# A change to a kernel

A Trainium2 kernel in Tile. Each change is traced through the code before it is run; then its result is given, and at the end why.

## The inputs

The reference program's inputs, by name, type and shape:

~~~text
x: float32 [3125, 256]
src: int32 [53125]
dst: int32 [53125]
L0_gnn_W1: float32 [256, 256]
L0_gnn_b1: float32 [256]
L0_gnn_W2: float32 [256, 256]
L0_gnn_b2: float32 [256]
L0_ffn_Wr: float32 [256, 8]
L0_ffn_br: float32 [8]
L0_ffn_ln_g: float32 [8, 256]
L0_ffn_ln_b: float32 [8, 256]
L0_ffn_W1: float32 [8, 256, 1024]
L0_ffn_b1: float32 [8, 1024]
L0_ffn_W2: float32 [8, 1024, 256]
L0_ffn_b2: float32 [8, 256]
L1_gnn_W: float32 [8, 256, 32]
L1_gnn_a: float32 [8, 160]
L1_ffn_gate_w: float32 [256, 16]
L1_ffn_gate_b: float32 [16]
L1_ffn_w1: float32 [16, 256, 512]
L1_ffn_b1: float32 [16, 512]
L1_ffn_w2: float32 [16, 512, 256]
L1_ffn_b2: float32 [16, 256]
L1_ffn_gamma: float32 [256]
L1_ffn_beta: float32 [256]
~~~

## The kernel

This version passes the check below. Parts that the changes do not touch are left out, as marked.

~~~python
from contextlib import ExitStack, contextmanager
import concourse.bass as bass
import concourse.tile as tile
from concourse import mybir
from concourse._compat import with_exitstack
F32 = mybir.dt.float32
BF16 = mybir.dt.bfloat16
F16 = mybir.dt.float16
I32 = mybir.dt.int32
AF = mybir.ActivationFunctionType
OP = mybir.AluOpType
AX = mybir.AxisListType
PSUM = bass.MemoryType.PSUM
DRAM = bass.MemoryType.DRAM
DVE = mybir.EngineType.DVE
# ... lines 16 to 18 left out
N = 3125
D = 256
P = 125
NB = N // P
E = 53125
EC = E // P
ES = 96
TE = 128
T = 464
HEADS = 8
# ... lines 29 to 31 left out
TG = T // 4
# ... lines 33 to 37 left out
US = 128
@contextmanager
def in_order(tc, engines):
    traced = tc.nc.cur_bb.bb.instructions
    n = len(traced)
    yield
    last = {}
    for ins in traced[n:]:
        if ins.engine in engines:
            if ins.engine in last:
                tc.add_manual_dep(ins, last[ins.engine], mybir.DependencyInfo(
                    mybir.DependencyClass.NoSync, mybir.DependencyReason.DATA), reason="order")
            last[ins.engine] = ins.name
# ... lines 51 to 79 left out
):
    nc = tc.nc
    V = nc.vector
    const = ctx.enter_context(tc.tile_pool(name="const", bufs=1))
    dram = ctx.enter_context(tc.tile_pool(name="dram", bufs=1, space=DRAM))
    small = ctx.enter_context(tc.tile_pool(name="small", bufs=4))
    edges = ExitStack()
    epool = edges.enter_context(tc.tile_pool(name="edges", bufs=1))
    srci = epool.tile([P, EC], I32)
    nc.sync.dma_start(srci, src.rearrange("(p c) -> p c", c=EC))
    dsti = epool.tile([P, EC], I32)
    nc.sync.dma_start(dsti, dst.rearrange("(p c) -> p c", c=EC))
    xa = const.tile([P, NB, D], F32)
    diff = const.tile([128, 128], F32)
    nc.gpsimd.iota(diff, pattern=[[1, 128]], base=0, channel_multiplier=-1,
                   allow_small_or_imprecise_dtypes=True)
    ident = const.tile([128, 128], F32)
    V.tensor_scalar(ident, diff, 0.0, None, op0=OP.is_equal)
    identb = const.tile([128, 128], BF16)
    V.tensor_scalar(identb, diff, 0.0, None, op0=OP.is_equal)
    row = const.tile([128, T2], F32)
    nc.gpsimd.iota(row, pattern=[[1, T2]], base=0, channel_multiplier=0,
                   allow_small_or_imprecise_dtypes=True)
    pcol = const.tile([128, 1], F32)
    nc.gpsimd.iota(pcol, pattern=[[0, 1]], base=0, channel_multiplier=1,
                   allow_small_or_imprecise_dtypes=True)
    minus_row = const.tile([128, 1], F32)
    V.tensor_scalar(minus_row, pcol, -1.0, -1.0, op0=OP.mult, op1=OP.add)
    one = const.tile([128, 1], F32)
    V.memset(one, 1.0)
    eps_t = const.tile([128, 1], F32)
    V.memset(eps_t, EPS)
    def spread(pool, name, src_ap, width, parts=P):
        t = pool.tile([parts, width], F32, name=name)
        nc.sync.dma_start(t, bass.AP(tensor=src_ap.tensor, offset=src_ap.offset,
                                     ap=[[0, parts], [1, width]]))
        return t
    routers = {}
    for n, wr, br in ((8, f0_wr, f0_br), (16, f1_wr, f1_br)):
        wrt = const.tile([128, 2, n], F32, name=f"wrt{n}")
        nc.sync.dma_start(wrt, wr.rearrange("(k p) e -> p k e", p=128))
        routers[n] = wrt, spread(const, f"brt{n}", br, n)
    def layernorm(o, i, on_act=False):
# ... lines 123 to 128 left out
        nc.scalar.activation(sd, mv[:, :, 1], AF.Sqrt, bias=eps_t[:P])
        rs = small.tile([P, NB], F32, name="rs", bufs=1)
        V.reciprocal(rs, sd)
        if on_act:
            off = small.tile([P, NB], F32, name="off", bufs=1)
            V.scalar_tensor_tensor(off, mv[:, :, 0], -1.0, rs, op0=OP.mult, op1=OP.mult)
            for b in range(NB):
                nc.scalar.activation(o[:, b], i[:, b], AF.Identity, bias=off[:, b:b + 1],
                                     scale=rs[:, b:b + 1])
            return
        for b in range(NB):
            V.tensor_scalar(o[:, b], i[:, b], mv[:, b, 0:1], rs[:, b:b + 1],
                            op0=OP.subtract, op1=OP.mult)
# ... lines 142 to 147 left out
    def scales(src, b0, twice=False):
# ... lines 149 to 154 left out
        nc.scalar.activation(sd, mv[:, :, 1], AF.Sqrt, bias=eps_t[:P])
        rs = small.tile([P, GB], F32, name="rs_g", bufs=NB // GB)
        V.reciprocal(rs, sd)
        if twice:
# ... lines 159 to 162 left out
            nc.scalar.activation(sd, var, AF.Sqrt, bias=eps_t[:P])
# ... lines 164 to 169 left out
    didx = epool.tile([TE, T], I32)
    blk = epool.tile([1, T], I32)
# ... lines 172 to 174 left out
    didx2 = const.tile([TE, T2], I32)
    loc2 = const.tile([TE, T2], F32)
    blk2 = const.tile([1, NP], I32)
    loc_dram = dram.tile([T2, TE], F16)
    pen_dram = dram.tile([T2, TE], BF16)
    goes_on = const.tile([128, 2], F32)
    on_row = const.tile([HEADS, NP], F32)
    alone_row = const.tile([HEADS, NP], F32)
    def gnn0_nodes(table, dpool, work, psum):
        w = dpool.tile([128, 2, 2 * D], F32)
        nc.sync.dma_start(w, g0_w.rearrange("(k p) o -> p k o", p=128))
        bias = spread(dpool, "bias", g0_b1, D)
        bias2 = spread(dpool, "bias2", g0_b2, D)
        x_v = x.rearrange("(b p) d -> p b d", p=P)
        for b0 in range(0, NB, GB):
            for lo, hi in ((0, 112), (112, P)):
                nc.sync.dma_start(xa[lo:hi, b0:b0 + GB], x_v[lo:hi, b0:b0 + GB])
        V.tensor_add(bias, bias, bias2)
# ... lines 193 to 195 left out
        for b0 in range(0, NB, GB):
            rs, off, _ = scales(xa, b0)
            xn = work.tile([P, GB, D], F32, name="xn")
            for i in range(GB):
                nc.scalar.activation(xn[:, i], xa[:, b0 + i], AF.Identity, bias=off[:, i:i + 1],
                                     scale=rs[:, i:i + 1])
            nc.gpsimd.tensor_add(xa[:, b0:b0 + GB], xa[:, b0:b0 + GB],
                                 bias[:, None, :].to_broadcast([P, GB, D]))
# ... lines 204 to 219 left out
    with tc.tile_pool(name="order", bufs=1) as pool, \
            tc.tile_pool(name="orderw", bufs=8) as work, \
            tc.tile_pool(name="order_ps", bufs=1, space=PSUM) as psum, \
            tc.tile_pool(name="g0d", bufs=1) as dpool, \
            tc.tile_pool(name="g0dw", bufs=2) as nwork, \
            tc.tile_pool(name="g0dps", bufs=2, space=PSUM) as npsum:
        spill = dram.tile([TE * T, 1], I32, name="spill")
        nothing = pool.tile([TE, T], I32)
# ... lines 228 to 230 left out
        V.tensor_copy(iota, row[:P, :T])
        srcf = pool.tile([P, EC], F32)
        V.tensor_copy(srcf, srci)
        quo_i = pool.tile([P, EC], I32)
# ... lines 235 to 238 left out
        V.scalar_tensor_tensor(rest, quo, -float(P), srcf, op0=OP.mult, op1=OP.add)
        neg = pool.tile([P, EC], F32)
        V.tensor_scalar(neg, rest, 0.0, None, op0=OP.is_lt)
        V.tensor_sub(quo, quo, neg)
        V.scalar_tensor_tensor(rest, neg, float(P), rest, op0=OP.mult, op1=OP.add)
        part_i = pool.tile([P, EC], I32)
        V.tensor_single_scalar(part_i, dsti, 9, op=OP.arith_shift_right)
        val = pool.tile([P, 2, EC], F32)
        V.tensor_scalar(rest, rest, 8.0, 8.0, op0=OP.mult, op1=OP.add)
        V.tensor_add(val[:, 0], rest, part_i)
        V.tensor_single_scalar(part_i, dsti, 511, op=OP.bitwise_and)
        V.tensor_copy(val[:, 1], part_i)
        packed = pool.tile([P, ES], I32)
        V.scalar_tensor_tensor(packed, val[:, 0, EC - ES:], 512.0, val[:, 1, EC - ES:],
                               op0=OP.mult, op1=OP.add)
        V.reciprocal(rest, val[:, 0])
        V.tensor_mul(val[:, 1], val[:, 1], rest)
        with in_order(tc, (PE,)):
# ... lines 257 to 259 left out
            for k in range(NB):
                V.tensor_scalar(inb[:, k], quo, float(k), None, op0=OP.is_equal)
# ... lines 262 to 270 left out
            V.tensor_scalar(before, diff[:P, :P], 0.0, None, op0=OP.is_gt)
# ... lines 272 to 279 left out
            tiles_i = pool.tile([128, NB], I32)
            V.tensor_copy(total, p_total)
            V.tensor_scalar(tiles_i, total, float(2 * TE - 1), None, op0=OP.add)
            V.tensor_single_scalar(tiles_i, tiles_i, 8, op=OP.arith_shift_right)
            tiles_f = pool.tile([128, NB], F32)
            V.tensor_scalar(tiles_f, tiles_i, 2.0, None, op0=OP.mult)
            ends = pool.tile([128, NB], F32)
            V.tensor_tensor_scan(ends, tiles_f, tiles_f, 0.0, op0=OP.add, op1=OP.max)
            begin = pool.tile([P, NB], F32)
            V.tensor_sub(begin, ends[:P], tiles_f[:P])
            V.tensor_scalar(begin, begin, float(TE), -1.0, op0=OP.mult, op1=OP.add)
            V.tensor_add(begin, begin, from_here)
            V.tensor_sub(begin[:, 1:], begin[:, 1:], cnt[:, :NB - 1, EC - 1])
            p_col = psum.tile([NB, 1], F32, name="p_small")
            nc.tensor.matmul(p_col, per, ones[:, 0:1], start=True, stop=True)
            col_i = pool.tile([NB, 1], I32)
            V.tensor_scalar(col_i, p_col, float(2 * TE - 1), None, op0=OP.add)
            V.tensor_single_scalar(col_i, col_i, 8, op=OP.arith_shift_right)
# ... lines 298 to 300 left out
            V.tensor_scalar(upto, diff[:NB, :NB], 0.0, None, op0=OP.is_ge)
# ... lines 302 to 305 left out
            past = pool.tile([NB - 1, T], F32)
            V.tensor_scalar(past, row[:NB - 1, :T], ends_c[:NB - 1], None, op0=OP.is_ge)
            p_blk = psum.tile([TE, T], F32, name="p_small")
            nc.tensor.matmul(p_blk, ones[:NB - 1], past, start=True, stop=True)
# ... lines 310 to 312 left out
            for q in range(4):
                nc.tensor.matmul(p_bc[:, q:q + 1], past[:, q * TG:(q + 1) * TG], ones[:NB - 1, 0:1],
# ... lines 315 to 317 left out
            for k in range(NB):
                V.scalar_tensor_tensor(cnt[:, k], cnt[:, k], begin[:, k:k + 1], inb[:, k],
                                       op0=OP.add, op1=OP.mult)
                nc.tensor.matmul(p_pos, ident[:P, :P], cnt[:, k], start=(k == 0), stop=(k == NB - 1))
            pos_i = pool.tile([P, EC], I32)
            V.tensor_copy(pos_i, p_pos)
            in_tile_i = pool.tile([P, EC], I32)
            V.tensor_single_scalar(in_tile_i, pos_i, TE - 1, op=OP.bitwise_and)
            in_tile = pool.tile([P, EC], F32)
            V.tensor_copy(in_tile, in_tile_i)
            V.tensor_single_scalar(pos_i, pos_i, 7, op=OP.arith_shift_right)
            at_tile = pool.tile([P, EC], F32)
            V.tensor_copy(at_tile, pos_i)
            to_place = pool.tile([P, ES], I32)
            V.scalar_tensor_tensor(to_place, in_tile[:, EC - ES:], float(T), at_tile[:, EC - ES:],
# ... lines 333 to 342 left out
            for c in range(EC - ES):
                here = work.tile([P, 2, TE], F16)
                V.tensor_scalar(here[:, 0], iota[:, :TE], in_tile[:, c:c + 1],
                                val[:, 0, c:c + 1], op0=OP.is_equal, op1=OP.mult)
                nc.scalar.activation(here[:, 1], here[:, 0], AF.Copy, scale=val[:, 1, c:c + 1])
                there = work.tile([P, T], F16)
                V.tensor_scalar(there, iota, at_tile[:, c:c + 1], None, op0=OP.is_equal)
# ... lines 350 to 354 left out
        spilled = pool.tile([TE, T], I32)
# ... lines 356 to 360 left out
        V.scalar_tensor_tensor(code, p_val[0], 512.0, spilled, op0=OP.mult, op1=OP.add)
        code_i = pool.tile([TE, T], I32)
        V.tensor_add(code_i, code, p_val[1])
        loc_i = pool.tile([TE, T], I32)
        V.tensor_single_scalar(loc_i, code_i, 12, op=OP.arith_shift_right)
        V.tensor_scalar(loc, loc_i, -1.0, None, op0=OP.add)
        V.tensor_single_scalar(didx, code_i, 4095, op=OP.bitwise_and)
    def block_of(t):
        return nc.values_load(blk[0:1, t:t + 1], engines=[DVE], min_val=0, max_val=NB - 1,
                              skip_runtime_bounds_check_because="a sum of NB - 1 comparisons")
    def sources(pool, t0, g):
        s = pool.tile([TE, g, P], F32, name="s")
        V.tensor_tensor(s, loc[:, t0:t0 + g, None].to_broadcast([TE, g, P]),
                        row[:, None, :P].to_broadcast([TE, g, P]), op=OP.is_equal)
# ... lines 375 to 381 left out
    def whole(pool, o, i, shape, name):
        a = pool.tile(shape, I32, name=f"{name}a")
        V.tensor_copy(a, i)
        c = pool.tile(shape, I32, name=f"{name}c")
        V.tensor_single_scalar(c, a, TE - 1, op=OP.bitwise_and)
        V.tensor_single_scalar(a, a, 7, op=OP.arith_shift_right)
        V.tensor_copy(o[0], a)
        V.tensor_copy(o[1], c)
    def sort(pool, work, psum, pair_step):
# ... lines 391 to 405 left out
        prior = [pool.tile([TG, T], F16, name=f"prior{q}") for q in range(4)]
        pairs_i = pool.tile([128, NB], I32, name="pairs_i")
        pairs = pool.tile([128, NB], F32, name="pairs")
        begin = pool.tile([128, NB], F32, name="begin2")
# ... lines 410 to 412 left out
        def constants():
            V.tensor_scalar(not_before, diff, 0.0, -1.0, op0=OP.is_le, op1=OP.mult)
            V.tensor_scalar(upto, diff, 0.0, None, op0=OP.is_ge)
            V.memset(ones, 1.0)
            V.tensor_scalar(ident1, diff, 0.0, None, op0=OP.is_equal)
# ... lines 418 to 420 left out
            V.tensor_copy(iota, row)
            V.tensor_scalar(target, didx, -float(N // 2), None, op0=OP.add)
            V.tensor_scalar(nowhere, loc, 0.0, float(TE * 512), op0=OP.is_lt, op1=OP.mult)
            yield
            for q in range(4):
                at = small.tile([TG, 1], F32, name="at", bufs=2)
                V.tensor_scalar(at, pcol[:TG], float(q * TG), None, op0=OP.add)
                V.tensor_scalar(same[q], blk_row[:TG], blk_col[:, q:q + 1], None, op0=OP.is_equal)
                V.scalar_tensor_tensor(prior[q], row[:TG, :T], at, same[q], op0=OP.is_gt,
                                       op1=OP.mult)
                yield
            V.tensor_scalar(pairs_i, total, float(2 * TE - 1), None, op0=OP.add)
            V.tensor_single_scalar(pairs_i, pairs_i, 8, op=OP.arith_shift_right)
            V.tensor_copy(pairs, pairs_i)
            V.tensor_tensor_scan(begin, pairs, pairs, 0.0, op0=OP.add, op1=OP.max)
            V.tensor_sub(begin, begin, pairs)
            V.tensor_scalar(begin, begin, float(2 * TE), None, op0=OP.mult)
            yield
            V.tensor_tensor(mine, blk_col[:, :, None].to_broadcast([TG, 4, NB]),
                            row[:TG, None, :NB].to_broadcast([TG, 4, NB]), op=OP.is_equal)
            V.tensor_mul(at_begin, mine, begin[:TG, None, :].to_broadcast([TG, 4, NB]))
            V.tensor_reduce(base, at_begin, AX.X, OP.add)
            yield
        def flags_act(t0, n):
            s = work.tile([TE, n, P], F16, name=f"s_act{n}")
            for j in range(n):
                nc.scalar.activation(s[:, j], row[:, :P], AF.Abs,
                                     bias=minus_loc[:, t0 + j:t0 + j + 1])
                yield s
            nc.scalar.activation(s, s, AF.Relu, scale=-1.0, bias=one)
            yield s
        def flags(t0):
            s = work.tile([TE, G, P], F16, name="s16", bufs=4)
            V.tensor_tensor(s, loc[:, t0:t0 + G, None].to_broadcast([TE, G, P]),
                            row[:, None, :P].to_broadcast([TE, G, P]), op=OP.is_equal)
# ... lines 456 to 490 left out
        for picks, o in ((same, p_all), (prior, p_prior)):
# ... lines 492 to 515 left out
        def known():
# ... lines 517 to 526 left out
            V.tensor_mul(pick, begin[:NB], ident[:NB, :NB])
            from_b = pool.tile([NB, 1], F32, name="from_b")
            V.tensor_reduce(from_b, pick, AX.X, OP.add)
# ... lines 530 to 533 left out
            V.tensor_scalar(none, start, own, float(TE * 512), op0=OP.is_ge, op1=OP.mult)
# ... lines 535 to 543 left out
            for k in range(NB + 1):
                if last:
                    nc.tensor.matmul(p_begins, *last, start=(k == 1), stop=(k == NB))
                if k < NB:
                    here = work.tile([P, TE], F16, name="here_n")
                    V.tensor_scalar(here, iota[:P, :TE], cols[:, 1, k:k + 1], None,
                                    op0=OP.is_equal)
                    there = work.tile([P, T2], F16, name="there")
                    V.tensor_scalar(there, iota[:P], cols[:, 0, k:k + 1], None, op0=OP.is_equal)
# ... lines 553 to 558 left out
            past = pool.tile([NB, T2], F16, name="past2")
            V.tensor_scalar(past, row[:NB], tile_b, None, op0=OP.is_ge)
            yield
            p_blk = psum.tile([TE, T2], F32, name="p_known")
            nc.tensor.matmul(p_blk, ones[:NB], past, start=True, stop=True)
# ... lines 564 to 570 left out
            V.tensor_scalar(is_b, blkr[:NB], pcol[:NB], end_b, op0=OP.is_equal, op1=OP.mult)
            ones32 = pool.tile([NB, TE], F32, name="ones32")
            V.memset(ones32, 1.0)
            place = pool.tile([TE, T2], F32, name="place")
            nc.gpsimd.iota(place, pattern=[[TE, T2]], base=0, channel_multiplier=1,
# ... lines 576 to 581 left out
            V.tensor_tensor(valid, place, p_end, op=OP.is_lt)
            pen = pool.tile([TE, T2], F32, name="pen")
            V.tensor_tensor(pen, place, p_end, op=OP.is_equal)
# ... lines 585 to 588 left out
            V.tensor_scalar(pen, pen, 0.0, -BIG, op0=OP.is_gt, op1=OP.mult)
# ... lines 590 to 597 left out
            V.tensor_tensor(keep[:, 1:], blkr[:, 1:], blkr[:, :T2 - 1], op=OP.is_equal)
# ... lines 599 to 607 left out
            V.scalar_tensor_tensor(on, before, 0.0, valid, op0=OP.is_equal, op1=OP.mult)
            V.tensor_mul(in_block, in_block, valid)
            V.scalar_tensor_tensor(loc2, on, float(P + 1), in_block, op0=OP.mult, op1=OP.max)
            yield
            source = pool.tile([TE, T2], F32, name="source")
            V.scalar_tensor_tensor(source, blkr, float(P), in_block, op0=OP.mult, op1=OP.add)
# ... lines 614 to 616 left out
            V.tensor_copy(first_row, ident[:, 0:1].to_broadcast([TE, 128]))
# ... lines 618 to 623 left out
            V.tensor_tensor(src_p[:, :NP - 1], src_p[:, :NP - 1],
                            p_next[:, 1:, None].to_broadcast([TE, NP - 1, 2]), op=OP.is_equal)
# ... lines 626 to 628 left out
            V.scalar_tensor_tensor(loc2, source, float(P + 2), loc2, op0=OP.mult, op1=OP.max)
# ... lines 630 to 639 left out
            for i, e in enumerate((0, TE - 1)):
                V.tensor_copy(edge_row[:, i], ident[:, e:e + 1].to_broadcast([TE, HEADS]))
# ... lines 642 to 675 left out
        def alike(k):
            st = st_of[k]
            p_like = psum.tile([TE, 4, TE], F32, name="p_like")
            nc.tensor.matmul(p_like, ident1, not_before[:, None, :].to_broadcast([TE, 4, TE]),
# ... lines 680 to 683 left out
        def liked(k):
            like_of[k] = work.tile([TE, 4, TE], F16, name="like")
            nc.scalar.activation(like_of[k], p_like_of.pop(k), AF.Relu)
# ... lines 687 to 699 left out
        def places(b):
# ... lines 701 to 703 left out
            pos = work.tile([TE, n], F32, name="pos2")
            V.scalar_tensor_tensor(pos, o[:, :, 0], float(TE), nowhere[:, t0:t0 + n],
                                   op0=OP.mult, op1=OP.add)
            V.tensor_add(pos, pos, o[:, :, 1])
            parts = work.tile([TE, 2, n], F32, name="parts2")
            whole(work, [parts[:, 0], parts[:, 1]], pos, [TE, n], "pos2")
            ready.extend((t0 + i, i, parts) for i in range(n))
        def place_flags(t, i, parts):
            here = work.tile([TE, TE], F16, name="here2", bufs=6)
            V.tensor_scalar(here, iota[:, :TE], parts[:, 1, i:i + 1], None, op0=OP.is_equal)
            there = work.tile([TE, T2], F16, name="there2", bufs=6)
            V.tensor_scalar(there, iota, parts[:, 0, i:i + 1], target[:, t:t + 1],
                            op0=OP.is_equal, op1=OP.mult)
# ... lines 717 to 756 left out
        V.tensor_scalar(didx2, p_target, float(N // 2), None, op0=OP.add)
    def gnn0():
        with tc.tile_pool(name="g0", bufs=1) as pool, tc.tile_pool(name="g0w", bufs=3) as work, \
                tc.tile_pool(name="so", bufs=1) as so_pool, tc.tile_pool(name="sow", bufs=3) as so_work:
# ... lines 761 to 763 left out
            with tc.tile_pool(name="g0ps", bufs=3, space=PSUM) as psum, \
                    tc.tile_pool(name="sops", bufs=1, space=PSUM) as so_psum:
                gz_of, s_of, part_of, at = {}, {}, {}, {}
# ... lines 767 to 770 left out
                def add(p):
                    to_acc = acc[:, bass.ds(at.pop(p) * ZW, ZW)]
                    V.tensor_add(to_acc, to_acc, part_of.pop(p))
                def pair_step(p):
# ... lines 775 to 789 left out
                    at[p] = block_of(2 * p)
                    if p % 4 == 1 and 2 * p + 6 < T:
                        s_of[(2 * p + 6) // G] = sources(work, 2 * p + 6, G)
                with in_order(tc, (PE, DVE, ACT)):
# ... lines 794 to 806 left out
    def gnn1_consts(pool):
# ... lines 808 to 812 left out
        with tc.tile_pool(name="g1d", bufs=1) as dpool:
            a = spread(dpool, "a", g1_a, 5 * D, parts=128)
            nc.sync.dma_start(a_col, g1_a[3 * D:].rearrange("(a k p) -> p a k", k=2, p=128))
            head = dpool.tile([128, 1], F32)
            V.tensor_scalar(head, pcol, 32.0, None, op0=OP.is_ge)
            for edge in (64.0, 96.0):
                V.scalar_tensor_tensor(head, pcol, edge, head, op0=OP.is_ge, op1=OP.add)
            V.tensor_scalar(a_col[:, 1], a_col[:, 1], -0.5, None, op0=OP.mult)
            for k in range(2):
                for i in range(TC // 2):
                    V.tensor_scalar(to_head[:, i, k, 32 * i:32 * i + HEADS], row[:, :HEADS],
                                    head, None, op0=OP.is_equal)
# ... lines 825 to 830 left out
            for k in range(2):
                for i in range(2):
                    wc = dpool.tile([128, D], F32)
                    V.tensor_mul(wc, w[:, k, :D], c12[:, i])
                    V.tensor_reduce(w[:, k, D + i * HEADS:D + (i + 1) * HEADS],
                                    wc.rearrange("p (h d) -> p h d", d=HD), AX.X, OP.add)
        return to_head, a_col, w, half5
    def gnn1(consts, both, puts):
# ... lines 839 to 842 left out
        with tc.tile_pool(name="g1", bufs=1) as pool:
# ... lines 844 to 850 left out
            with tc.tile_pool(name="g1y", bufs=1) as ypool, \
                    tc.tile_pool(name="g1dw", bufs=3) as work, \
                    tc.tile_pool(name="g1dps", bufs=3, space=PSUM) as psum:
                tview = table.rearrange("(b p) f -> p b f", p=P)
                for b0, y in zip(range(0, NB, GB), results(ypool, both, puts)):
# ... lines 856 to 859 left out
                    for i in range(GB):
                        nc.scalar.activation(xn[:, i], xa[:, b0 + i], AF.Identity,
                                             bias=off[:, i:i + 1], scale=rs[:, i:i + 1])
# ... lines 863 to 870 left out
                    nc.gpsimd.tensor_mul(sq, sq, half5[:P, None, :].to_broadcast([P, GB, D]))
                    s5 = work.tile([P, GB, HEADS], F32)
                    V.tensor_reduce(s5.rearrange("p b h -> p (b h)"),
                                    sq.rearrange("p b (h d) -> p (b h) d", d=HD), AX.X, OP.add)
# ... lines 875 to 877 left out
                    for lo, hi in ((0, 112), (112, P)):
                        nc.sync.dma_start(tview[lo:hi, group, :D], hp[lo:hi, group, :D])
                        nc.sync.dma_start(tview[lo:hi, group, D:], hp[lo:hi, group, HW:])
            with tc.tile_pool(name="g1g", bufs=3) as gpool, \
                    tc.tile_pool(name="g1w", bufs=2) as work, \
                    tc.tile_pool(name="g1u", bufs=4) as upool, \
                    tc.tile_pool(name="g1pg", bufs=1, space=PSUM) as ps_g, \
                    tc.tile_pool(name="g1pt", bufs=2, space=PSUM) as ps_t, \
                    tc.tile_pool(name="g1ps", bufs=1, space=PSUM) as ps_s, \
                    tc.tile_pool(name="g1pp", bufs=2, space=PSUM) as ps_p:
# ... lines 888 to 897 left out
                def begin(c):
# ... lines 899 to 913 left out
                def distances(c):
                    k = chunks[c]
                    k["st"] = work.tile([P, TC * TE], F32, name="st")
                    nc.scalar.activation(k["st"], k["locr"][:P], AF.Abs, bias=minus_row[:P])
                def starts(c):
                    st = chunks[c]["st"]
                    nc.scalar.activation(st, st, AF.Relu, scale=-1.0, bias=one[:P])
# ... lines 921 to 944 left out
                def factors(g):
                    u = upool.tile([128, 2, 2 * TE], F32, name="u", bufs=3)
                    nc.scalar.activation(u, pairs[g]["pt"], AF.Abs)
                    f = upool.tile([128, 2, 2 * TE], F32, name="f")
                    for h in range(2):
                        nc.scalar.activation(f[:, h], u[:, h], AF.Identity,
                                             bias=a_col[:, 0, h:h + 1],
                                             scale=a_col[:, 1, h:h + 1])
# ... lines 953 to 970 left out
                def scores(c):
                    k = chunks[c]
                    k["al"] = work.tile([128, 2 * TE], F32, name="al")
                    nc.scalar.activation(k["al"], k["p_lin"], AF.Copy, scale=0.2)
# ... lines 975 to 992 left out
                def flags(c):
                    t0 = c * TC
                    s = work.tile([TE, TC, P + 2], F32, name="s")
                    V.tensor_tensor(s, loc2[:, t0:t0 + TC, None].to_broadcast([TE, TC, P + 2]),
                                    row[:, None, 1:P + 3].to_broadcast([TE, TC, P + 2]),
                                    op=OP.is_equal)
# ... lines 999 to 1011 left out
                def weighted(g):
                    k, i = chunks[g // PC], g % PC
                    v = k["v"]
                    V.tensor_mul(
                        v[:, 2 * i:2 * i + 2, :D].rearrange("e t (h d) -> e t h d", d=HD),
                        k["gd"][:, 2 * i:2 * i + 2, :D].rearrange("e t (h d) -> e t h d", d=HD),
                        v[:, 2 * i:2 * i + 2, D:, None].to_broadcast([TE, 2, HEADS, HD]))
# ... lines 1019 to 1042 left out
                for c in range(2):
                    begin(c)
                    targets(c)
                with in_order(tc, (PE, DVE, ACT)):
# ... lines 1047 to 1049 left out
                    for g in range(NP + 12):
                        if g % PC == 0 and g // PC + 2 < NC:
                            begin(g // PC + 2)
                        if g % PC == 0 and 2 <= g // PC + 1 < NC:
                            targets(g // PC + 1)
                        for stage, behind, of_chunk in steps:
# ... lines 1056 to 1063 left out
                            if stage is added and 0 <= g - 9 < NP:
                                at_dve[g - 9] = block(g - 9, DVE)
            with tc.tile_pool(name="g1j", bufs=1) as jpool, \
                    tc.tile_pool(name="g1jw", bufs=3) as work, \
                    tc.tile_pool(name="g1jp", bufs=1, space=PSUM) as psum:
                own = jpool.tile([HEADS, 2, NP], F32)
                p_own = psum.tile([HEADS, 2, 4, NP // 4], F32, name="p_own", bufs=1)
                tiny = jpool.tile([128, 1], F32)
                V.memset(tiny, 1e-16)
                for i in range(2):
                    for r in range(4):
                        nc.tensor.matmul(p_own[:, i, r], ident[:, 32 * r:32 * r + HEADS],
                                         top_of[i], start=True, stop=True)
                for i in range(2):
                    V.tensor_copy(own[:, i].rearrange("h (c r) -> h r c", r=4), p_own[:, i])
                fix = jpool.tile([128, 2, 2, HW], F32)
                nc.gpsimd.memset(fix, 0.0)
                nc.sync.dma_start(fix[:, 0, 0], apart[:128, 0])
                nc.sync.dma_start(fix[:NP - 128, 1, 0], apart[128:, 0])
                nc.sync.dma_start(fix[1:, 0, 1], apart[:127, 1])
                nc.sync.dma_start(fix[:NP - 128, 1, 1], apart[127:NP - 1, 1])
                off = jpool.tile([HEADS, NP], F32)
                V.tensor_scalar(off, alone_row, -1.0, BIG, op0=OP.add, op1=OP.mult)
                f = jpool.tile([HEADS, NP], F32)
                V.tensor_tensor_scan(f, off, own[:, 1], -BIG, op0=OP.add, op1=OP.max)
                m = jpool.tile([HEADS, NP], F32)
                V.memset(m[:, 0:1], -BIG)
                V.tensor_tensor(m[:, 1:], own[:, 0, 1:], f[:, :NP - 1], op=OP.max)
                more = jpool.tile([HEADS, NP], F32)
                V.memset(more[:, NP - 1:], -BIG)
                V.tensor_mul(more[:, :NP - 1], alone_row[:, :NP - 1], on_row[:, 1:])
                V.tensor_scalar(more[:, :NP - 1], more[:, :NP - 1], -1.0, BIG, op0=OP.add,
                                op1=OP.mult)
                V.tensor_tensor_scan(backwards(m, 0, NP - 1), backwards(more, 0, NP - 1),
                                     backwards(m, 0, NP - 1), -BIG, op0=OP.add, op1=OP.max)
                both = jpool.tile([HEADS, 2, NP], F32)
                V.tensor_sub(both[:, 0], own[:, 0], m)
                V.memset(both[:, 1, 0:1], 0.0)
                V.tensor_sub(both[:, 1, 1:], f[:, :NP - 1], m[:, 1:])
                V.tensor_scalar_min(both, both, 0.0)
                nc.scalar.activation(both, both, AF.Exp)
                V.tensor_mul(both[:, 0], both[:, 0], on_row)
                head_of = jpool.tile([HEADS, NP], F32)
                V.memset(head_of[:, 0:1], 0.0)
                V.tensor_mul(head_of[:, 1:], alone_row[:, :NP - 1], on_row[:, 1:])
                V.tensor_sub(head_of[:, 1:], on_row[:, 1:], head_of[:, 1:])
                V.tensor_mul(both[:, 1], both[:, 1], head_of)
                scale = jpool.tile([128, 2, 2, HEADS], F32)
                V.memset(scale, 0.0)
                rhs = jpool.tile([128, 2, 2, HW], F32)
                hot = jpool.tile([128, 2, N], F32)
                number = jpool.tile([128, N], F32)
                nc.gpsimd.iota(number, pattern=[[1, N]], base=1, channel_multiplier=0,
                               allow_small_or_imprecise_dtypes=True)
                for g in range(2):
                    n = min(128, NP - g * 128)
                    for i in range(2):
                        ps = psum.tile([128, HEADS], F32, name="ps")
                        nc.tensor.transpose(ps[:n], both[:, i, g * 128:g * 128 + n],
                                            ident[:HEADS, :HEADS])
                        V.tensor_copy(scale[:n, g, i], ps[:n])
                    for i in range(2):
                        V.tensor_mul(rhs[:, g, i, :D].rearrange("q (h d) -> q h d", d=HD),
                                     fix[:, g, i, :D].rearrange("q (h d) -> q h d", d=HD),
                                     scale[:, g, i, :, None].to_broadcast([128, HEADS, HD]))
                        V.tensor_mul(rhs[:, g, i, D:], fix[:, g, i, D:], scale[:, g, i])
                    V.tensor_add(rhs[:, g, 0], rhs[:, g, 0], rhs[:, g, 1])
                    V.tensor_scalar(hot[:, g], number, goes_on[:, g:g + 1], None, op0=OP.is_equal)
                accv = acc.rearrange("p (b f) -> p b f", f=HW)
                for b0 in range(0, NB, GB):
                    den = work.tile([P, GB, HEADS], F32, name="den", bufs=2)
                    nums = []
                    for i in range(GB):
                        b = b0 + i
                        num = psum.tile([P, HW], F32, name="num", bufs=6)
                        nums.append(num)
                        nc.tensor.matmul(num, ident[:P, :P], accv[:, b], start=True, stop=False)
                        for g in range(2):
                            nc.tensor.matmul(num, hot[:, g, b * P:(b + 1) * P], rhs[:, g, 0],
                                             start=False, stop=(g == 1))
                        nc.scalar.activation(den[:, i], num[:, D:], AF.Identity, bias=tiny[:P])
                    V.reciprocal(den, den)
                    for i in range(GB):
                        o = work.tile([P, D], F32, name="o")
                        V.tensor_mul(o.rearrange("p (h d) -> p h d", d=HD),
                                     nums[i][:, :D].rearrange("p (h d) -> p h d", d=HD),
                                     den[:, i, :, None].to_broadcast([P, HEADS, HD]))
# ... lines 1151 to 1158 stand in the diff
        shape = [P, NB, n]
        iota = row[:P, None, :n].to_broadcast(shape)
        hot = [pool.tile(shape, F32, name=f"hot{i}") for i in range(2)]
        best = [pool.tile([P, NB], F32, name=f"best{i}") for i in range(2)]
        cand = pool.tile(shape, F32, name="cand")
        first = pool.tile([P, NB], F32, name="first")
        rest = pool.tile(shape, F32, name="rest")
        cur = logits
        for i in range(2):
            V.tensor_reduce(best[i], cur, AX.X, OP.max)
            V.tensor_tensor(cand, cur, best[i][:, :, None].to_broadcast(shape), op=OP.not_equal)
            V.scalar_tensor_tensor(cand, cand, 1000.0, iota, op0=OP.mult, op1=OP.add)
            V.tensor_reduce(first, cand, AX.X, OP.min)
            V.tensor_tensor(hot[i], iota, first[:, :, None].to_broadcast(shape), op=OP.is_equal)
            if i == 0:
                V.scalar_tensor_tensor(rest, hot[0], -BIG, logits, op0=OP.mult, op1=OP.add)
                cur = rest
        def softmax(w):
            V.tensor_sub(w[:, 1], best[1], best[0])
            nc.scalar.activation(w[:, 1], w[:, 1], AF.Exp)
            V.tensor_scalar_add(w[:, 0], w[:, 1], 1.0)
            V.reciprocal(w[:, 0], w[:, 0])
            V.tensor_mul(w[:, 1], w[:, 1], w[:, 0])
        return hot, softmax
    def places(pool, psum, hot, n, units, idx, uexp_i):
        both = pool.tile([P, n, NB], BF16, name="both")
        V.tensor_add(both, hot[0].rearrange("p b e -> p e b"), hot[1].rearrange("p b e -> p e b"))
# ... lines 1186 to 1197 stand in the diff
        V.tensor_copy(prior[:, 1:], last[:, :n - 1])
        need_i = pool.tile([128, n], I32, name="need_i")
        V.scalar_tensor_tensor(need_i, last, float(US - 1), prior, op0=OP.add, op1=OP.subtract)
        V.tensor_single_scalar(need_i, need_i, US.bit_length() - 1, op=OP.arith_shift_right)
        need = pool.tile([128, n], F32, name="need")
# ... lines 1203 to 1250 stand in the diff
        V.tensor_scalar(second, ids[:, 0], 31.5, None, op0=OP.is_ge)
        V.scalar_tensor_tensor(ids[:, 0], second, -32.0, ids[:, 0], op0=OP.mult, op1=OP.add)
        unused = pool.tile([128, tiles], F32, name="unused")
        V.tensor_scalar(unused, ids[:, 0], 0.5, None, op0=OP.is_lt)
        V.scalar_tensor_tensor(ids[:, 0], ids[:, 1], float(NB), ids[:, 0],
                               op0=OP.mult, op1=OP.add)
        V.scalar_tensor_tensor(ids[:, 0], unused, spare, ids[:, 0], op0=OP.mult, op1=OP.add)
        V.tensor_scalar(idx[:, 0], ids[:, 0], -1.0, None, op0=OP.add)
        own = pool.tile([128, tiles], F32, name="own")
        V.tensor_scalar(own, row[:, :tiles], 128.0, float(N), op0=OP.mult, op1=OP.add)
        V.tensor_mul(own, own, unused)
        V.scalar_tensor_tensor(own, second, float(N), own, op0=OP.mult, op1=OP.add)
        V.scalar_tensor_tensor(idx[:, 1], ids[:, 0], -1.0, own, op0=OP.add, op1=OP.add)
        return uexp
    def moe(gate, xl, n, hidden, wr, br, w1, b1, w2, b2, act, each, by_group=None, lng=None,
            lnb=None):
        nf = hidden // 128
        units = (2 * N + n * (US - 1)) // US
        tiles = units
        xtab = dram.tile([N + 128, D], F32, name=f"xtab{n}")
        sums = dram.tile([2 * N + units * US, D], F32, name=f"sums{n}")
        xtab_v = xtab[:N].rearrange("(p b) f -> p b f", b=NB)
        halves = ((0, 112), (112, P))
        nr = n * nf
        nj = nf
        if lng is not None:
            nr, nj = nr + 4 * n, nj + 4
        with tc.tile_pool(name="moe", bufs=1) as pool, \
                tc.tile_pool(name="moew", bufs=2) as wpool:
            w2a = pool.tile([128, n, nf, D], F32)
            w2f = w2a.rearrange("p e f d -> p (e f d)")
            b2t = pool.tile([128, n, D], F32)
            nc.sync.dma_start(b2t, bass.AP(tensor=b2.tensor, offset=b2.offset,
                                           ap=[[0, 128], [D, n], [1, D]]))
            idx = pool.tile([128, 2, tiles], I32)
            uexp_i = pool.tile([1, units], I32)
            byu = pool.tile([128, units, nj], F32)
            with tc.tile_pool(name="moer", bufs=1) as rpool, \
                    tc.tile_pool(name="moerw", bufs=2) as rwork, \
                    tc.tile_pool(name="moerp", bufs=2, space=PSUM) as psum, \
                    tc.tile_pool(name="moerp1", bufs=1, space=PSUM) as psum1:
                wrt, brt = routers[n]
                zero = rpool.tile([128, D], F32)
                nc.gpsimd.memset(zero, 0.0)
                nc.sync.dma_start(xtab[N:], zero)
                byp = rpool.tile([128, nr], F32)
                nc.sync.dma_start(byp[:, :n * nf], b1.rearrange("p e f -> p (e f)"))
                if lng is not None:
                    for i, a in enumerate((lng, lnb)):
                        lo = n * nf + 2 * n * i
                        nc.sync.dma_start(byp[:, lo:lo + 2 * n], a.rearrange("p e k -> p (e k)"))
                p_bye = psum1.tile([nr, 128], F32, name="p_pre")
                nc.tensor.transpose(p_bye, byp, ident)
                bye = rpool.tile([nr, 128], F32)
                nc.scalar.copy(bye, p_bye)
                logits = rpool.tile([P, NB, n], F32)
                for b0 in range(0, NB, GB):
                    for e in range(b0 * n // NB, (b0 + GB) * n // NB):
                        nc.sync.dma_start(w2a[:, e], w2[e].rearrange("(f p) d -> p f d", p=128))
                    rs, off, sd2 = by_group[b0 // GB] if by_group else scales(xa, b0)
                    if lng is None:
                        xn = xl[:, b0:b0 + GB]
                    else:
                        xn = rwork.tile([P, GB, D], F32, name="xn")
                    for i in range(GB):
                        nc.scalar.activation(xn[:, i], xa[:, b0 + i], AF.Identity,
                                             bias=off[:, i:i + 1], scale=rs[:, i:i + 1])
                    for lo, hi in halves:
                        nc.sync.dma_start(xtab_v[lo:hi, b0:b0 + GB], xn[lo:hi])
                    pl = psum.tile([P, GB, n], F32, name="pl")
                    for i in range(GB):
                        xr = rwork.tile([128, 2, P], F32, bufs=3)
                        transposed(psum, xr, xn[:, i])
                        for k in range(2):
                            nc.tensor.matmul(pl[:, i], xr[:, k], wrt[:, k], start=(k == 0),
                                             stop=(k == 1))
                    to_l = logits[:, b0:b0 + GB]
                    if lng is not None:
                        V.tensor_tensor(to_l, pl, sd2[:, :, None].to_broadcast([P, GB, n]),
                                        op=OP.mult)
                        pl = to_l
                    V.tensor_tensor(to_l, pl, brt[:, None, :].to_broadcast([P, GB, n]), op=OP.add)
                hot, softmax = top2(rpool, logits, n)
                uexp = places(rpool, psum1, hot, n, units, idx, uexp_i)
                want = rpool.tile([128, units, nj], F32)
                shape = [128, units, nf]
                V.scalar_tensor_tensor(want[:, :, :nf], uexp[:, :, None].to_broadcast(shape),
                                       float(nf), row[:, None, :nf].to_broadcast(shape),
                                       op0=OP.mult, op1=OP.add)
                if lng is not None:
                    shape = [128, units, 2]
                    for i in range(2):
                        lo = n * nf + 2 * n * i
                        V.scalar_tensor_tensor(
                            want[:, :, nf + 2 * i:nf + 2 * i + 2],
                            uexp[:, :, None].to_broadcast(shape), 2.0,
                            row[:, None, lo:lo + 2].to_broadcast(shape), op0=OP.mult, op1=OP.add)
                V.tensor_scalar(want, want, pcol, None, op0=OP.is_equal)
                step = 512 // nj
                for u0 in range(0, units, step):
                    m = min(step, units - u0)
# ... lines 1352 to 1355 left out
            with tc.tile_pool(name="moeh", bufs=2) as work, \
                    tc.tile_pool(name="moex", bufs=4) as xwork, \
                    tc.tile_pool(name="moeps", bufs=2, space=PSUM) as psum, \
                    tc.tile_pool(name="moeps3", bufs=3, space=PSUM) as psum3:
                puts = []
                def rows(u):
                    e = nc.values_load(uexp_i[0:1, u:u + 1], engines=[SP, DVE, PE], min_val=0,
# ... lines 1363 to 1369 left out
                    pt = psum.tile([128, 2, US], F32, name="pt")
                    for k in range(2):
                        nc.tensor.transpose(pt[:, k], xg[:, k * 128:(k + 1) * 128], ident)
                    xe = xwork.tile([128, 2, US], F32, name="xe")
# ... lines 1374 to 1382 left out
                for u in range(units):
                    e, w1t, xe = ahead
                    if u + 1 < units:
                        ahead = rows(u + 1)
                    ht = work.tile([128, nf, US], F32)
                    for f in range(nf):
                        ph = psum3.tile([128, US], F32, bufs=4)
# ... lines 1390 to 1392 left out
                        nc.scalar.activation(ht[:, f], ph, act, bias=byu[:, u, f:f + 1])
# ... lines 1394 to 1410 left out
    def results(ypool, both, puts):
        ys = []
        for b0 in range(0, NB, GB):
            y = ypool.tile([P, 2, GB, D], F32, name="y", bufs=NB // GB)
            ys.append(y)
            for i in range(2):
                for lo, hi in ((0, 112), (112, P)):
                    got = nc.sync.dma_start(y[lo:hi, i], both[i][lo:hi, b0:b0 + GB]).ins
# ... lines 1419 to 1428 left out
    gates = [const.tile([P, 2, NB], F32, name=f"gates{i}") for i in range(2)]
# ... lines 1430 to 1432 left out
    def ffn1():
        with tc.tile_pool(name="f1", bufs=1) as pool:
# ... lines 1435 to 1441 left out
            both, puts = moe(gates[1], xl, 16, 512, f1_wr, f1_br, f1_w1, f1_b1, f1_w2, f1_b2,
                             AF.Relu, each)
            with tc.tile_pool(name="f1y", bufs=1) as ypool:
                for b0, y in zip(range(0, NB, GB), results(ypool, both, puts)):
                    add_results(xl, b0, y, gates[1])
                    rs, off, _ = scales(xl, b0)
                    for i in range(GB):
                        b = b0 + i
                        nc.scalar.activation(xl[:, b], xl[:, b], AF.Identity,
                                             bias=off[:, i:i + 1], scale=rs[:, i:i + 1])
# ... lines 1452 to 1454 left out
                    for lo, hi in ((0, 112), (112, P)):
                        nc.sync.dma_start(out_v[lo:hi, b0:b0 + GB], xl[lo:hi, b0:b0 + GB])
    by_group = gnn0()
    edges.close()
    with tc.tile_pool(name="g1c", bufs=1) as cpool:
# ... lines 1460 to 1462 left out
def _laid_out(inputs):
    import numpy as np
    a = {name: np.asarray(v) for name, v in inputs.items()}
    flat = {
# ... lines 1467 to 1491 left out
    return {name: np.ascontiguousarray(v) for name, v in flat.items()}
def kernel(**inputs):
# ... lines 1494 to 1497 left out
    for name, v in _laid_out(inputs).items():
        arrays[f"in_{name}"] = v
        args.append(nc.dram_tensor(f"in_{name}", v.shape, mybir.dt.from_np(v.dtype),
# ... lines 1501 to 1506 left out
~~~

## The check

Each version is built for the chip and then run in the instruction-level simulator with its race detector on. The run must end, and the outputs must be finite and agree with the reference within bounds. A version can fail by a data race, a semaphore race, a deadlock, NaN or inf, wrong values, a read of memory that it has not written, or a refusal by the build. The simulator fills memory that was never written with NaN and refuses most reads of bytes that still belong to an earlier tile. Tile gives a tile its slot at its first write; tiles of one tag take their slots in the order in which the code first writes them, while other ready work may be reordered; a deadlock over slots is found when the kernel is built.

## Change 1, to the kernel above

~~~diff
--- before.py
+++ after.py
@@ -1151,8 +1151,8 @@
                         nc.gpsimd.tensor_add(xa[:, b0 + i], xa[:, b0 + i], o)
     spare = const.tile([128, 1], F32)
     V.tensor_scalar(spare, pcol, float(N + 1), None, op0=OP.add)
-    beforeb = const.tile([P, P], BF16)
-    V.tensor_scalar(beforeb, diff[:P, :P], 0.0, None, op0=OP.is_gt)
+    behindb = const.tile([P, P], BF16)
+    V.tensor_scalar(behindb, diff[:P, :P], 0.0, -1.0, op0=OP.is_le, op1=OP.mult)
     onesb = const.tile([P, 128], BF16)
     V.memset(onesb, 1.0)
     def top2(pool, logits, n):
@@ -1186,12 +1186,10 @@
         flat = both.rearrange("p e b -> p (e b)")
         p_tot = psum.tile([128, n * NB], F32, name="p_tot")
         nc.tensor.matmul(p_tot, onesb, flat, start=True, stop=True)
-        p_pre = psum.tile([P, n * NB], F32, name="p_pre")
-        nc.tensor.matmul(p_pre, beforeb, flat, start=True, stop=True)
-        tot = pool.tile([128, n * NB], F32, name="tot")
-        V.tensor_copy(tot, p_tot)
+        p_less = psum.tile([P, n * NB], F32, name="p_pre")
+        nc.tensor.matmul(p_less, behindb, flat, start=True, stop=True)
         run = pool.tile([128, n * NB], F32, name="run")
-        V.tensor_tensor_scan(run, tot, tot, 0.0, op0=OP.add, op1=OP.max)
+        V.tensor_tensor_scan(run, p_tot, p_tot, 0.0, op0=OP.add, op1=OP.max)
         last = run.rearrange("p (e b) -> p e b", b=NB)[:, :, NB - 1]
         prior = pool.tile([128, n], F32, name="prior")
         V.memset(prior[:, 0:1], 0.0)
@@ -1203,48 +1201,59 @@
         V.tensor_copy(need, need_i)
         ends = pool.tile([128, n], F32, name="uends")
         V.tensor_tensor_scan(ends, need, need, 0.0, op0=OP.add, op1=OP.max)
+        begin = pool.tile([128, n], F32, name="ubegin")
+        V.tensor_sub(begin, ends, need)
+        V.scalar_tensor_tensor(begin, begin, float(US), prior, op0=OP.mult, op1=OP.subtract)
+        place = pool.tile([P, n, NB], F32, name="place")
+        pflat = place.rearrange("p e b -> p (e b)")
+        V.tensor_add(pflat, run[:P], p_less)
+        V.tensor_add(place, place, begin[:P, :, None].to_broadcast([P, n, NB]))
+        tiles = units
+        pos = pool.tile([P, 2, NB], F32, name="pos")
+        for i in range(2):
+            at = pool.tile([P, NB, n], F32, name=f"at{i}")
+            V.tensor_mul(at, hot[i], place.rearrange("p e b -> p b e"))
+            V.tensor_reduce(pos[:, i], at, AX.X, OP.add)
+        hi_i = pool.tile([P, 2, NB], I32, name="hi_i")
+        lo_i = pool.tile([P, 2, NB], I32, name="lo_i")
+        V.tensor_copy(hi_i, pos)
+        V.tensor_single_scalar(lo_i, hi_i, 127, op=OP.bitwise_and)
+        V.tensor_single_scalar(hi_i, hi_i, 7, op=OP.arith_shift_right)
+        lo = pool.tile([P, NB], F32, name="lo")
+        minus_lo = pool.tile([P, NB], F32, name="minus_lo")
+        hi = pool.tile([P, 2, NB], F32, name="hi")
+        V.tensor_scalar(minus_lo, lo_i[:, 1], -1.0, None, op0=OP.mult)
+        V.tensor_copy(hi, hi_i)
+        V.tensor_copy(lo, lo_i[:, 0])
+        val = [pool.tile([P, 3, NB, tiles], BF16, name=f"val{i}") for i in range(2)]
+        slot = [pool.tile([P, NB, 128], BF16, name=f"slot{i}") for i in range(2)]
+        parts = ((0, 13), (13, NB))
+        for b in range(NB):
+            nc.scalar.activation(slot[1][:, b], row[:P, :128], AF.Abs, bias=minus_lo[:, b:b + 1])
+        for i in range(2):
+            V.tensor_tensor(val[i][:, 0], row[:P, None, :tiles].to_broadcast([P, NB, tiles]),
+                            hi[:, i, :, None].to_broadcast([P, NB, tiles]), op=OP.is_equal)
+            nc.scalar.activation(val[i][:, 1], val[i][:, 0], AF.Copy, scale=pcol[:P])
+        for i in range(2):
+            V.tensor_mul(val[i][:, 2], val[i][:, 0],
+                         row[:P, 1 + 32 * i:NB + 1 + 32 * i, None].to_broadcast([P, NB, tiles]))
+        for lo_b, hi_b in parts:
+            shape = [P, hi_b - lo_b, 128]
+            V.tensor_tensor(slot[0][:, lo_b:hi_b], row[:P, None, :128].to_broadcast(shape),
+                            lo[:, lo_b:hi_b, None].to_broadcast(shape), op=OP.is_equal)
+            nc.scalar.activation(slot[1][:, lo_b:hi_b], slot[1][:, lo_b:hi_b], AF.Relu,
+                                 scale=-1.0, bias=one[:P])
+        p_ids = psum.tile([128, 2, tiles], F32, name="p_ids")
+        for i in range(2):
+            for b in range(NB):
+                nc.tensor.matmul(p_ids, slot[i][:, b], val[i][:, 1:, b],
+                                 start=(i == 0 and b == 0), stop=(i == 1 and b == NB - 1))
         past = pool.tile([128, units, n - 1], F32, name="upast")
         V.tensor_tensor(past, row[:, :units, None].to_broadcast([128, units, n - 1]),
                         ends[:, None, :n - 1].to_broadcast([128, units, n - 1]), op=OP.is_ge)
         uexp = pool.tile([128, units], F32, name="uexp")
         V.tensor_reduce(uexp, past, AX.X, OP.add)
         V.tensor_copy(uexp_i, uexp[0:1])
-        begin = pool.tile([128, n], F32, name="ubegin")
-        V.tensor_sub(begin, ends, need)
-        V.scalar_tensor_tensor(begin, begin, float(US), prior, op0=OP.mult, op1=OP.subtract)
-        V.tensor_sub(run, run, tot)
-        place = pool.tile([P, n, NB], F32, name="place")
-        pflat = place.rearrange("p e b -> p (e b)")
-        V.tensor_add(pflat, run[:P], p_pre)
-        V.tensor_add(place, place, begin[:P, :, None].to_broadcast([P, n, NB]))
-        tiles = units
-        p_ids = psum.tile([128, 2, tiles], F32, name="p_ids")
-        for i in range(2):
-            at = pool.tile([P, NB, n], F32, name="at")
-            V.tensor_mul(at, hot[i], place.rearrange("p e b -> p b e"))
-            pos = pool.tile([P, NB], F32, name="pos")
-            V.tensor_reduce(pos, at, AX.X, OP.add)
-            hi_i = pool.tile([P, NB], I32, name="hi_i")
-            lo_i = pool.tile([P, NB], I32, name="lo_i")
-            V.tensor_copy(hi_i, pos)
-            V.tensor_single_scalar(lo_i, hi_i, 127, op=OP.bitwise_and)
-            V.tensor_single_scalar(hi_i, hi_i, 7, op=OP.arith_shift_right)
-            lo = pool.tile([P, NB], F32, name="lo")
-            hi = pool.tile([P, NB], F32, name="hi")
-            V.tensor_copy(hi, hi_i)
-            V.tensor_copy(lo, lo_i)
-            val = pool.tile([P, 2, NB, tiles], BF16, name=f"val{i}")
-            V.tensor_tensor(val[:, 0], row[:P, None, :tiles].to_broadcast([P, NB, tiles]),
-                            hi[:, :, None].to_broadcast([P, NB, tiles]), op=OP.is_equal)
-            nc.scalar.activation(val[:, 1], val[:, 0], AF.Copy, scale=pcol[:P])
-            V.tensor_mul(val[:, 0], val[:, 0],
-                         row[:P, 1 + 32 * i:NB + 1 + 32 * i, None].to_broadcast([P, NB, tiles]))
-            slot = pool.tile([P, NB, 128], BF16, name=f"slot{i}")
-            V.tensor_tensor(slot, row[:P, None, :128].to_broadcast([P, NB, 128]),
-                            lo[:, :, None].to_broadcast([P, NB, 128]), op=OP.is_equal)
-            for b in range(NB):
-                nc.tensor.matmul(p_ids, slot[:, b], val[:, :, b],
-                                 start=(i == 0 and b == 0), stop=(i == 1 and b == NB - 1))
         ids = pool.tile([128, 2, tiles], F32, name="ids")
         V.tensor_copy(ids, p_ids)
         second = pool.tile([128, tiles], F32, name="second")
~~~

### Trace

1. The hunks, in order.
- Hunk 1: `beforeb` (0/1, `is_gt`) becomes `behindb` (0/−1, `is_le` then `mult`), [125,125] BF16 in `const`.
- Hunk 2: `p_pre` becomes `p_less`, still tag `p_pre` in `psum1`. The SBUF copy `tot` goes, and the scan writing `run` takes `p_tot` as both inputs.
- Hunk 3a: `begin` and `place` move ahead of `past`/`uexp`; `V.tensor_sub(run, run, tot)` goes.
- Hunk 3b: `pos`, `hi_i`, `lo_i`, `hi` become [125,2,25]; tag `at` splits into `at0`, `at1`; `minus_lo` is new.
- Hunk 3c: `val{i}` grows from 2 to 3 planes; `slot1` is built on ScalarE by `Abs` and `Relu`; the `p_ids` matmuls read `val[i][:, 1:, b]`.

2. Hunk 1 and the place arithmetic. `diff[p,j] = j − p`, from `pattern=[[1, 128]]` and `channel_multiplier=-1`. The old matmul gave, at output partition j, the sum of `flat[p]` over p < j. `behindb[p,j]` is −1 where j ≤ p, so `p_less[j]` = −(sum over p ≥ j). Old: run − tot + sum(p<j). New: run − sum(p≥j). Because tot = sum(p<j) + sum(p≥j), the two are equal. With j = 0 and a column count of 7: old run − 7, new run − 7. The values 0 and −1 are exact in BF16, so the algebra holds provided `run` is right. The diff shows one use of `beforeb`; the omitted lines cannot be searched for another.

3. Hunk 2, the slot of tag `p_pre`. `p_bye = psum1.tile([nr, 128], F32, name="p_pre")` is written first, and its only reader is `nc.scalar.copy(bye, p_bye)`, which depends on nothing in `places`. `p_less` takes the slot after that. Its size is n·25 fp32: 200 (800 B) for n = 8, 400 (1600 B) for n = 16, inside one 2 KiB bank. It is read once by `V.tensor_add(pflat, run[:P], p_less)`, with one SBUF and one PSUM input. No cycle forms here.

4. Hunk 2, the scan's operands. The line is `V.tensor_tensor_scan(run, p_tot, p_tot, 0.0, op0=OP.add, op1=OP.max)`. `p_tot` comes from `psum.tile(...)`, and `places` is called as `places(rpool, psum1, ...)` with `psum1` declared `space=PSUM`. So both tensor inputs of one VectorE instruction lie in PSUM. Before the change both were `tot`, from `pool.tile`, in SBUF. Is that legal for VectorE? The Trainium skill, "PSUM — Partial Sum Buffer", states that a VectorE instruction may take at most one tensor input from PSUM, and that with two the chip reads the second as zeros with no error. The listed exceptions are pointer scalars and the match-value pairs. A scan's second stream is a full [128, n·25] tensor and is neither. Naming the same tile twice still gives two tensor inputs, and no exception is stated for it. The instruction breaks a hardware rule on operands, both times `places` is traced, whatever the schedule.

5. What the scan would compute if it ran. Each step is state = max(state + in0[t], in1[t]). With in1 read as zeros and counts 3, 0, 5 the states are 3, 3, 8; with in1 intact they are max(3,3) = 3, max(3,0) = 3, max(8,5) = 8. Counts are never negative, so the zeros would be harmless in value. The fault of step 4 is therefore one of operand legality, visible statically, and not one of numbers. The builder's own check of this rule is not among the printed lines.

6. Hunk 3a, removal of the in-place subtraction. `last` is a view of `run`, read by the lines for `prior` and `need_i`. `run` now stays the inclusive sum and is written only by the scan. The removed line carried a write-after-read order that nothing needs any more. `past` reads `ends`, which `V.tensor_sub(begin, ends, need)` leaves unchanged, so moving `uexp` later alters no value; its readers `want` and `values_load` come after `places` returns.

7. Hunk 3b, positions. units = (6250 + 8·127)//128 = 56 for n = 8 and (6250 + 16·127)//128 = 64 for n = 16. Trip i = 0 writes `pos[:, 0]`, trip i = 1 writes `pos[:, 1]`, both before `V.tensor_copy(hi_i, pos)` reads all of it. `lo_i` is taken from `hi_i` before the shift overwrites it, as the code order gives Tile. For pos = 300: lo = 44, hi = 2. `lo` and `minus_lo` each have a writer ahead of their first reader. `lo_b`, `hi_b` are separate names, so `lo` and `hi` are not shadowed.

8. `slot[1]` on ScalarE. For b = 0, 12, 24: `slot[1][:, b]` = |j − lo| for j in 0..127, at most 127, exact in BF16. Then relu(1 − |j − lo|) is 1 at j = lo and 0 elsewhere. `parts` (0,13) and (13,25) cover all 25 blocks for both slots. The in-place `Relu` reads only what the 25 `Abs` calls wrote. `one` was set by `V.memset(one, 1.0)`.

9. The `val` planes against the decode. Plane 0 is the one-hot of the tile, plane 1 = one-hot × p (`scale=pcol[:P]`), plane 2 = one-hot × (b + 1 + 32i). The matmul streams planes 1 and 2, so `ids[:, 0]` now holds p and `ids[:, 1]` holds the block code. In the old code `val[:, 0]` carried the block code and `val[:, 1]` carried p. The unchanged lines still test `ids[:, 0]` against 31.5 for `second`, against 0.5 for `unused`, and form `ids[:, 1]`·25 + `ids[:, 0]`. Take p = 40, b = 3, i = 0: the old index is 40·25 + 4 − 1 = 1003, which matches `(p b)` in `xtab_v`. New: `second` = 1, 40 − 32 = 8, then 4·25 + 8 − 1 = 107. Take p = 0: the entry is marked unused. The planes are swapped, so tokens are gathered from and scattered to wrong rows. The largest used index, 57·25 + 92 − 1 = 1516, stays inside `xtab`. Some true rows of `sums` would go unwritten, and the lines that read them are partly left out.

10. `p_ids` and space. [128, 2, tiles] fp32 is 448 B or 512 B, one bank, one group of 50 matmuls with `start` on the first only. Each `val` grows by 25·64·2 = 3200 B per partition, 6400 B together, `at1` adds 1600 B and `tot` frees 1600 B. The total of SBUF in use cannot be formed from the printed lines.

11. Weighing. Two faults are certain. The scan with two PSUM tensor inputs (step 4) is a static breach of an operand rule and is met when the kernel is built, before anything runs. The swapped planes (step 9) act only at run time and would give wrong values or reads of unwritten `sums` rows if the scan were accepted. The version is expected to fail, first by the build refusing the scan.

Verdict before the run: the build refuses it (chance of passing: 2 in 100).

### Result

The version was refused by the build.

~~~text
AssertionError: tensor_tensor_scan: data0 and data1 cannot both be in PSUM
  line 1470, in kernel_body: gnn1(consts, *ffn0(by_group))
  line 1440, in ffn0: return moe(gates[0], None, 8, 1024, f0_wr, f0_br, f0_w1, f0_b1, f0_w2, f0_b2, AF.Gelu,
  line 1343, in moe: uexp = places(rpool, psum1, hot, n, units, idx, uexp_i)
  line 1192, in places: V.tensor_tensor_scan(run, p_tot, p_tot, 0.0, op0=OP.add, op1=OP.max)
~~~

## Trying a fix

Step 4 found it: line 1192's `data0` and `data1` are both `p_tot`, which lies in PSUM. A zeroed `run` as second input keeps the copy removed. Step 9's hidden fault also needs a cure: the block code must be plane 1 and p plane 2.

~~~diff
--- before.py
+++ after.py
@@ -1190,5 +1190,6 @@
         nc.tensor.matmul(p_less, behindb, flat, start=True, stop=True)
         run = pool.tile([128, n * NB], F32, name="run")
-        V.tensor_tensor_scan(run, p_tot, p_tot, 0.0, op0=OP.add, op1=OP.max)
+        V.memset(run, 0.0)
+        V.tensor_tensor_scan(run, p_tot, run, 0.0, op0=OP.add, op1=OP.max)
         last = run.rearrange("p (e b) -> p e b", b=NB)[:, :, NB - 1]
         prior = pool.tile([128, n], F32, name="prior")
@@ -1234,7 +1235,7 @@
             V.tensor_tensor(val[i][:, 0], row[:P, None, :tiles].to_broadcast([P, NB, tiles]),
                             hi[:, i, :, None].to_broadcast([P, NB, tiles]), op=OP.is_equal)
-            nc.scalar.activation(val[i][:, 1], val[i][:, 0], AF.Copy, scale=pcol[:P])
+            nc.scalar.activation(val[i][:, 2], val[i][:, 0], AF.Copy, scale=pcol[:P])
         for i in range(2):
-            V.tensor_mul(val[i][:, 2], val[i][:, 0],
+            V.tensor_mul(val[i][:, 1], val[i][:, 0],
                          row[:P, 1 + 32 * i:NB + 1 + 32 * i, None].to_broadcast([P, NB, tiles]))
         for lo_b, hi_b in parts:
~~~

The scan now has one PSUM input, and max(state + count, 0) is the running sum because counts are never negative. The kernel already scans in place over `m`. With the planes exchanged, p = 40 and b = 3 decode to 1003 again. The patch adds no tile. The risks left are the SBUF total, which the larger `val` tiles raise by 6400 B, and a use of `beforeb` in a left-out line; both look smaller than the chance of a clean run. Chance of passing: 85 in 100.

The patched version was refused by the build.

~~~text
ValueError: Not enough space for pool "moer" with 55.90625 kb per partition, max_allocated=0 in MemoryType.SB. There was 54.25 kb per partition left
  Pool allocated at kernel.py:1298
  line 1514, in kernel: kernel_body(tc, *args)
~~~

### A second try, on top of the first

The operand refusal is gone and a space fault that it hid shows: `moer` needs 55.90625 kb, 57248 B per partition, and 54.25 kb, 55552 B, are left. The printed tiles of `rpool` come near this total for n = 16, where `units` is 64, and far below it for n = 8. Each `val{i}` has 3·25·64·2 = 9600 B; the third plane, which change 1 added, costs 3200 B in each. Saving only the missing 1696 B is not enough, since `moerw` follows with three `xr` buffers of 1000 B. One shared `at` would free 1600 B. Two planes free 6400 B: plane 0 keeps the one-hot until ScalarE has written one-hot × p to plane 1, then is multiplied in place by the block code.

~~~diff
--- before.py
+++ after.py
@@ -1227,5 +1227,5 @@
         V.tensor_copy(hi, hi_i)
         V.tensor_copy(lo, lo_i[:, 0])
-        val = [pool.tile([P, 3, NB, tiles], BF16, name=f"val{i}") for i in range(2)]
+        val = [pool.tile([P, 2, NB, tiles], BF16, name=f"val{i}") for i in range(2)]
         slot = [pool.tile([P, NB, 128], BF16, name=f"slot{i}") for i in range(2)]
         parts = ((0, 13), (13, NB))
@@ -1235,7 +1235,7 @@
             V.tensor_tensor(val[i][:, 0], row[:P, None, :tiles].to_broadcast([P, NB, tiles]),
                             hi[:, i, :, None].to_broadcast([P, NB, tiles]), op=OP.is_equal)
-            nc.scalar.activation(val[i][:, 2], val[i][:, 0], AF.Copy, scale=pcol[:P])
+            nc.scalar.activation(val[i][:, 1], val[i][:, 0], AF.Copy, scale=pcol[:P])
         for i in range(2):
-            V.tensor_mul(val[i][:, 1], val[i][:, 0],
+            V.tensor_mul(val[i][:, 0], val[i][:, 0],
                          row[:P, 1 + 32 * i:NB + 1 + 32 * i, None].to_broadcast([P, NB, tiles]))
         for lo_b, hi_b in parts:
@@ -1248,5 +1248,5 @@
         for i in range(2):
             for b in range(NB):
-                nc.tensor.matmul(p_ids, slot[i][:, b], val[i][:, 1:, b],
+                nc.tensor.matmul(p_ids, slot[i][:, b], val[i][:, :, b],
                                  start=(i == 0 and b == 0), stop=(i == 1 and b == NB - 1))
         past = pool.tile([128, units, n - 1], F32, name="upast")
~~~

For n = 16 `moer` falls to 50848 B, leaving 4704 B of the 55552 B for `moerw`, whose printed tiles need 3000 B. Tile makes the in-place product wait for ScalarE's read of plane 0, and no slot is awaited, so no cycle arises. The matmul gives the block code to `ids[:, 0]` and p to `ids[:, 1]`, as the decode expects. What remains is a left-out tile in `moerw` or a left-out use of `beforeb`, both unlikely. Chance of passing: 90 in 100.

The patched version passed the check.

The run confirms that the scan with one PSUM input, the plane order and the space pass together; the patched version was not run on a chip. The patch cures the operand fault and the space fault. It gives up the third plane of `val`, and with it an overlap: the product by the block code now waits for ScalarE's read of plane 0. No run tested the plane order alone.

## Why change 1 failed

A VectorE instruction may take at most one tensor input from PSUM. The builder's assertion enforces this for the scan, and the Trainium skill, "PSUM — Partial Sum Buffer", states it. Before the change `V.tensor_copy(tot, p_tot)` protected the scan, because both inputs were the SBUF copy.

The runs brought out a second rule: a pool's size per partition is the sum over its tags of the largest tile of the tag times the tag's buffers, with padding, and it has to fit in what the pools already open leave, with room for the pools opened after it. The two-plane `val` tiles of the kernel before the change kept `moer` small enough.

The order of the planes is a third matter. The unchanged decode takes the block code from `ids[:, 0]` and p from `ids[:, 1]`, so the matmul has to stream them in that order.

On a chip. The build refuses this version, so no program exists and nothing reaches a chip.

The trace in hindsight. Step 4 decided the first refusal. The doubt in step 5, that the builder's check was not printed, is settled: the assertion exists and fires while `places` is traced. Step 10 counted the growth of 6400 B and left the total open; the second run showed that it does not fit. Step 2's doubt over `beforeb` is settled too, since the patched version builds without it. The swapped planes of step 9 were never run, since the build stopped first, but the indices 1003, 107 and 1516 recount correctly, and the patched version passes with the block code in plane 0. Step 9 bounded only the entries marked used: a true token with p = 0 or p = 32 would be marked unused, and block code·25 plus `spare` can then lie past the N + 128 rows of `xtab`, an effect that step 11 leaves out.

To carry over. When a change drops an SBUF copy of a matmul result and points a VectorE instruction at the PSUM tile, count that instruction's tensor inputs in PSUM: at most one is allowed, and naming the same tile twice counts as two. Pointer scalars do not count, nor do the inputs of the match-value pairs. When the same change enlarges tiles, a refusal of the first kind can hide one over space.
